# A change to a kernel

A Trainium2 kernel in Tile for eight cores. Each change is traced through the code before it is run; then its result is given, and at the end why.

## The reference

~~~python
import numpy as np
import jax
import jax.numpy as jnp
def _softmax(x, axis=-1):
    return jax.nn.softmax(x, axis=axis)
def _gelu(x):
    return jax.nn.gelu(x, approximate=True)
def _silu(x):
    return jax.nn.silu(x)
def _sigmoid(x):
    return jax.nn.sigmoid(x)
def _layernorm(x, axis=-1, eps=1e-05):
    m = jnp.mean(x, axis=axis, keepdims=True)
    v = jnp.var(x, axis=axis, keepdims=True)
    return (x - m) / jnp.sqrt(v + eps)
def _scatter_add(tgt, idx, src, axis=0):
    return tgt.at[idx].add(src)
def _segment_sum(src, seg, n):
    return jax.ops.segment_sum(src, seg, n)
kernel_name = 'mk_rec_standalone_d1_rec_r8_120f6f'
def setup_float32(seed: int=0):
    np.random.seed(seed)
    _w = jnp.asarray
    def _rec_inputs():
        import jax
        import jax.numpy as jnp
        _rk = jax.random.key(0)
        r_x = -0.000611745 + 1.00059 * jax.random.normal(jax.random.fold_in(_rk, 1), (2048, 39, 16), jnp.float32)
        return r_x
    r_x = _rec_inputs()
    def _L0_rec_setup():
        import jax, jax.numpy as jnp
        import numpy as np
        key = jax.random.key(0)
        k1, k2, k3 = jax.random.split(key, 3)
        B, M, D = (512, 39, 16)
        H = [128, 128]
        x = jax.random.normal(k1, (B, M, D), dtype=jnp.float32)
        W0 = jax.random.normal(k2, (1, M * M, H[0]), dtype=jnp.float32) * 0.05
        W1 = jax.random.normal(k3, (1, M * H[0], H[1]), dtype=jnp.float32) * 0.05
        return {'x': x, 'W0': W0, 'W1': W1}
    _L0_rec_all = _L0_rec_setup()
    _L0_rec_in = {k: v for k, v in _L0_rec_all.items() if k in ('W0', 'W1')}
    del _L0_rec_all
    return {'r_x': r_x, 'L0_rec_W0': _L0_rec_in['W0'], 'L0_rec_W1': _L0_rec_in['W1']}
def reference_float32(r_x, L0_rec_W0, L0_rec_W1):
    import jax
    import jax.numpy as jnp
    def _L0_rec_ref(x, W0, W1):
        import jax, jax.numpy as jnp
        import numpy as np
        m = x.shape[1]
        x0 = x
        xk = x
        outs = []
        for W in (W0, W1):
            Hk = xk.shape[1]
            Hn = W.shape[-1]
            Wr = W.reshape(m, Hk, Hn)
            xk = jnp.einsum('bid,bjd,ijh->bhd', x0, xk, Wr)
            outs.append(xk)
        result = jnp.concatenate(outs, axis=1)
        return jnp.sum(result, axis=-1)
    y = _L0_rec_ref(r_x, L0_rec_W0, L0_rec_W1)
    return y
_drawn_inputs = setup_float32
def setup_float32(seed=0):
    import zlib
    import numpy as np
    out = dict(_drawn_inputs(seed))
    spreads = {}
    factors = {}
    for name, (base, spread) in spreads.items():
        noise = np.random.default_rng([zlib.crc32(name.encode()), seed]).standard_normal(out[name].shape)
        drawn = base * np.exp(spread * noise) if base else spread * noise
        out[name] = jnp.asarray(drawn.astype(out[name].dtype))
    for name, factor in factors.items():
        out[name] = (out[name] * factor).astype(out[name].dtype)
    return out
def setup_inputs():
    return {k: jnp.asarray(v).astype(jnp.bfloat16) for k, v in setup_float32(0).items()}
def reference(**inputs):
    out = reference_float32(**{k: v.astype(jnp.float32) for k, v in inputs.items()})
    return jax.tree.map(lambda v: v.astype(jnp.bfloat16), out)
~~~

## The kernel

This version passes the check below.

~~~python
import numpy as np
import ml_dtypes
import concourse.bass as bass
from concourse import mybir
from concourse.replica_groups import get_cc_xor_peer_info
M = 39
SH = [(0, 0, 0), (1, 10, 19), (3, 18, 33), (16, 22, 28), (0, 7, None)]
PAIRS = [(0, 1), (0, 2), (1, 2), (0, 3), (1, 3), (2, 3), (0, 4)]
def input_shard_spec():
    return {"r_x": (("core_a", "core_b", "hbm"), None, None)}
def _consts():
    sel = np.zeros((2, 128, 5, 128), np.float32)
    for v in range(5):
        for k in range(3):
            if SH[v][k] is None:
                continue
            for i in range(M):
                src = (i + SH[v][k]) % M
                sel[0, src, v, k * M + i] = 1
                sel[1, M + src, v, k * M + i] = 1
    e39 = np.zeros((128, M), np.float32)
    for i in range(M):
        e39[i, i] = 1
    ident = np.eye(128, dtype=np.float32)
    mask = np.zeros((128, 2), np.float32)
    for p in range(128):
        mask[p, (p // 16) % 2] = 1
    blob = np.concatenate([sel[0, :, 0:2].reshape(128, 256), sel[1, :, 0:2].reshape(128, 256), sel[0, :, 2:5].reshape(128, 384), sel[1, :, 2:5].reshape(128, 384), e39, ident, np.zeros((128, 1), np.float32)], axis=1)
    idx = np.zeros((117, 14), np.uint32)
    for t, (u, v) in enumerate(PAIRS):
        for k in range(3):
            for i in range(M):
                if SH[v][k] is None or SH[u][k] is None:
                    continue
                p = (i + SH[u][k]) % M
                q = (i + SH[v][k]) % M
                idx[k * M + i, 2 * t] = p * M + q
                idx[k * M + i, 2 * t + 1] = q * M + p
    return blob.astype(ml_dtypes.bfloat16), idx, mask
def kernel(tc, ins, outs):
    nc = tc.nc
    with tc.manual_schedule():
        _body(tc, nc, ins, outs)
def _body(tc, nc, ins, outs):
    bf = mybir.dt.bfloat16
    f32 = mybir.dt.float32
    x, W0, W1, out = ins["r_x"], ins["L0_rec_W0"], ins["L0_rec_W1"], outs[0]
    blob, idxn, maskn = _consts()
    NB = blob.shape[1]
    cb = nc.inline_tensor(blob, name="cblob")
    ci = nc.inline_tensor(idxn, name="cidx")
    cm = nc.inline_tensor(maskn, name="cmask")
    KR = [117, 117, 117, 117, 117, 117, 78]
    TA = [0, 1, 2, 3, 4, 6, 5]
    TB = [0, 1, 2, 3, 5, 6, 4]
    POOLB = [5, 4]
    HWT = [1, 3, 6]
    A = nc.scalar.copy
    V = nc.vector.tensor_copy
    TT = ("T0", "T1", "T2", "T3")
    LL = ("L0", "L1", "L2", "L3")
    GM = ((0, 6), (6, 11), (11, 16))
    with tc.sbuf_pool(name="sb", bufs=1) as sb, tc.psum_pool(name="ps", bufs=1) as pp, \
            tc.tile_pool(name="dr", bufs=1, space=bass.MemoryType.DRAM) as dr:
        xsA = sb.tile([2 * M, 2, 512], bf, name="xsA")
        xsB = sb.tile([M, 128, 16], bf, name="xsB")
        xd = dr.tile([2 * M, 2048], bf, name="xd")
        cb0 = sb.tile([2 * M, 512], bf, name="cb0")
        cb1 = sb.tile([2 * M, 768], bf, name="cb1")
        cb2 = sb.tile([128, NB - 1280], bf, name="cb2")
        cit = sb.tile([128, 14], mybir.dt.uint32, name="cit")
        cmt = sb.tile([128, 2], f32, name="cmt")
        w0g = [sb.tile([128, 2, 128], bf, name=f"w0g{t}") for t in range(7)]
        w0s = [sb.tile([128, 128], bf, name=f"w0s{t}") for t in range(7)]
        w1 = [sb.tile([128, 13, 128], bf, name=f"w1_{p}") for p in range(3)]
        recv = [sb.tile([128, n, 256], bf, name=f"recv{k}") for k, n in enumerate((8, 3, 4))]
        ot = [sb.tile([128, 256], bf, name=f"ot{h}") for h in range(2)]
        warm = sb.tile([128, 512], bf, name="warm")
        scr = sb.tile([128, 8], bf, name="scr")
        XR = [117, 117, 117, 117, 78]
        XA = [sb.tile([128, 2048], bf, name=f"xA{v}") for v in range(5)]
        XB = [sb.tile([128, 2048], bf, name=f"xB{v}") for v in range(5)]
        Z = [[sb.tile([128, 2048], bf, name=f"z{t}h{h}") for t in range(7)] for h in range(2)]
        x1 = [[sb.tile([128, 4, 128], bf, name=f"x1h{h}k{k}") for k in range(4)] for h in range(2)]
        xb = [sb.tile([128, 16, 2, 40], bf, name=f"xb{h}") for h in range(2)]
        gs = [sb.tile([128, 40, 128], bf, name=f"gs{h}") for h in range(2)]
        def xtile(h, v, m):
            return (XA, XB)[h][v][:, m * 128:(m + 1) * 128]
        def load_xA(n):
            for g in range(2):
                b0 = 64 * n + 32 * g
                nc.sync.dma_start(out=xsA[g * M:(g + 1) * M, n].rearrange("p (b d) -> p b d", d=16), in_=x[b0:b0 + 32, :, :].rearrange("b i d -> i b d"))
        W0v = W0[0]
        def segs(t):
            for k, s in enumerate(SH[PAIRS[t][1]]):
                if s is None:
                    continue
                n = M - s
                if s == 0:
                    nc.sync.dma_start(out=w0g[t][0:M, 0], in_=bass.AP(W0v.tensor, W0v.offset, [[40 * 128, n], [1, 128]]))
                    continue
                nc.sync.dma_start(out=w0g[t][k * M:k * M + n], in_=bass.AP(W0v.tensor, W0v.offset + s * 128, [[40 * 128, n], [38 * s * 128, 2], [1, 128]]))
                if s:
                    nc.sync.dma_start(out=w0g[t][k * M + n:(k + 1) * M], in_=bass.AP(W0v.tensor, W0v.offset + n * 128, [[40 * 128, s], [38 * n * 128, 2], [1, 128]]))
        def xbload(v):
            nk = 3 if v < 4 else 2
            s0 = SH[v][0]
            st = SH[v][1] - SH[v][0]
            a = xd[:]
            nc.sync.dma_start(out=XB[v][0:nk * M], in_=bass.AP(a.tensor, a.offset + s0 * 2048, [[st * 2048, nk], [2048, M], [1, 2048]]))
        nc.sync.dma_start(out=cb0[:], in_=cb[0:2 * M, 0:512])
        load_xA(0)
        nc.sync.dma_start(out=cit[0:117], in_=ci[:, :])
        load_xA(1)
        nc.sync.dma_start(out=cb1[:], in_=cb[0:2 * M, 512:1280])
        nc.sync.dma_start(out=xsB[:], in_=x[128:256, :, :].rearrange("b i d -> i b d"))
        nc.sync.dma_start(out=cmt[:], in_=cm[:, :])
        nc.sync.dma_start(out=cb2[:], in_=cb[:, 1280:NB])
        segs(1)
        for k in range(2):
            nc.sync.dma_start(out=xd[k * M:(k + 1) * M], in_=xsB.rearrange("p b d -> p (b d)"))
        segs(3)
        xbload(0)
        xbload(1)
        segs(6)
        xbload(2)
        xbload(3)
        xbload(4)
        for p in range(3):
            nc.sync.dma_start(out=w1[p][:], in_=W1[0, 13 * 128 * p:13 * 128 * (p + 1)].rearrange("(i j) h -> j i h", j=128))
        nc.vector.memset(warm[:], 0.0)
        nc.gpsimd.memset(w0g[6][0:M, 1], 0.0)
        nc.scalar.copy(scr[:], warm[:, 0:8])
        for t in range(7):
            if t in HWT:
                continue
            for o in range(2):
                nc.gpsimd.indirect_dma_start(
                    out=w0g[t][0:117, o, :], out_offset=None, in_=W0[0],
                    in_offset=bass.IndirectOffsetOnAxis(ap=cit[0:117, 2 * t + o:2 * t + o + 1], axis=0))
        for h in range(2):
            for s in range(2):
                nc.gpsimd.tensor_copy(xb[h][:, :, s, 39:40], cmt[:, s:s + 1].unsqueeze(1).to_broadcast([128, 16, 1]))
        e39 = cb2[:, 0:39]
        ident = cb2[:, 39:167]
        def selw(v, g):
            c = (g * 256 + v * 128) if v < 2 else (g * 384 + (v - 2) * 128)
            return (cb0 if v < 2 else cb1)[:, c:c + 128]
        def bank(tag, nm):
            return pp.tile([128, 512], f32, name=nm, tag=tag)
        def selA(v, c, tag):
            n, g = c // 2, c % 2
            pt = bank(tag, f"psA{v}{c}")
            nc.tensor.matmul(pt[:], lhsT=selw(v, g), rhs=xsA[:, n], start=True, stop=True)
            return XA[v][0:XR[v], c * 512:(c + 1) * 512], pt[0:XR[v]]
        def zmul(h, t, eng, parts=1, which=None):
            u, v = PAIRS[t]
            r = KR[t]
            X = (XA, XB)[h]
            n = 2048 // parts
            for g in (range(parts) if which is None else (which,)):
                c = slice(g * n, (g + 1) * n)
                eng.tensor_mul(Z[h][t][0:r, c], X[u][0:r, c], X[v][0:r, c])
        def w0add(t):
            r = KR[t]
            nc.vector.tensor_add(w0s[t][0:r], w0g[t][0:r, 0], w0g[t][0:r, 1])
        def l1(h, pl, t):
            r = KR[t]
            T = (TA, TB)[h]
            for m in range(16):
                nc.tensor.matmul(pl[m // 4][:, (m % 4) * 128:(m % 4 + 1) * 128], lhsT=Z[h][t][0:r, m * 128:(m + 1) * 128], rhs=w0s[t][0:r],
                                 start=(t == T[0] and m % 4 == 0), stop=(t == T[-1]), skip_group_check=True)
        def x1ev(h, pl, engs):
            for k in range(4):
                engs[k](x1[h][k].rearrange("p a b -> p (a b)"), pl[k][:])
        def xt(h, tags):
            px = [bank(tags[k], f"px{h}{k}") for k in range(2)]
            for m in range(16):
                nc.tensor.matmul(px[m // 8][:, (m % 8) * M:(m % 8 + 1) * M], lhsT=xtile(h, 0, m)[0:117], rhs=e39[0:117], start=True, stop=True)
            for k in range(2):
                for s in range(2):
                    nc.scalar.mul(xb[h][:, 8 * k:8 * k + 8, s, 0:M], px[k][:, 0:312].rearrange("p (m i) -> p m i", i=M), cmt[:, s:s + 1])
        def gpass(h, k, tags, engs):
            m0, m1 = GM[k]
            nm = m1 - m0
            pg = [bank(tags[q], f"pg{h}{k}{q}") for q in range(4)]
            for m in range(m0, m1):
                for q in range(4):
                    nc.tensor.matmul(pg[q][:, (m - m0) * 80:(m - m0 + 1) * 80], lhsT=x1[h][m // 4][32 * q:32 * q + 32, m % 4],
                                     rhs=xb[h][32 * q:32 * q + 32, m].rearrange("p s i -> p (s i)"), start=True, stop=True)
            gv = gs[h].rearrange("p i (m q s) -> p q m s i", q=4, s=2)
            for q in range(4):
                engs[q](gv[:, q, m0:m1], pg[q][:, 0:80 * nm].rearrange("p (m s i) -> p m s i", s=2, i=40))
        def w1mm(po, h, i0, i1):
            for i in range(i0, i1):
                nc.tensor.matmul(po[:, 0:128], lhsT=gs[h][:, i], rhs=w1[i // 13][:, i % 13], start=(i == 0), stop=(i == M - 1))
        def r1mm(h, tag):
            pr = bank(tag, f"pr{h}")
            nc.tensor.matmul(pr[:, 0:128], lhsT=gs[h][:, M], rhs=ident, start=True, stop=True)
            A(ot[h][:, 0:128], pr[:, 0:128])
        pw = bank("L3", "pw")
        def dummy(n):
            for _ in range(n):
                nc.tensor.matmul(pw[:], lhsT=warm[:, 0:128], rhs=warm[:], start=True, stop=True)
        dummy(7)
        ev = {}
        for v, c, tag in ((0, 0, "T0"), (1, 0, "T1"), (0, 1, "T2"), (1, 1, "T3"), (0, 2, "L0"), (1, 2, "L1"), (0, 3, "L2"), (1, 3, "L3")):
            ev[v, c] = selA(v, c, tag)
        for c in range(4):
            A(*ev[0, c])
            (A if c == 2 else V)(*ev[1, c])
            if c == 1:
                zmul(0, 0, nc.vector, 2, 0)
        def sels(f, v, tags):
            es = [f(v, k, tags[k]) for k in range(4)]
            for e in es:
                A(*e)
        sels(selA, 2, TT)
        sels(selA, 3, LL)
        zmul(0, 0, nc.vector, 2, 1)
        w0add(0)
        plA = [bank(t, f"plA{t}") for t in TT]
        l1(0, plA, 0)
        zmul(0, 1, nc.vector, 2)
        w0add(1)
        l1(0, plA, 1)
        sels(selA, 4, LL)
        zmul(0, 2, nc.vector)
        w0add(2)
        l1(0, plA, 2)
        zmul(0, 5, nc.gpsimd)
        zmul(0, 3, nc.vector)
        w0add(3)
        l1(0, plA, 3)
        xt(0, LL[0:2])
        zmul(0, 4, nc.vector)
        w0add(4)
        l1(0, plA, 4)
        zmul(0, 6, nc.vector)
        w0add(6)
        w0add(5)
        l1(0, plA, 6)
        l1(0, plA, 5)
        for t in POOLB:
            zmul(1, t, nc.gpsimd)
        for t in TB:
            if t not in POOLB:
                zmul(1, t, nc.vector)
        x1ev(0, plA, (A, A, A, A))
        plB = [bank(t, f"plB{t}") for t in LL]
        l1(1, plB, TB[0])
        l1(1, plB, TB[1])
        gpass(0, 0, TT, (A, V, A, V))
        l1(1, plB, TB[2])
        l1(1, plB, TB[3])
        gpass(0, 1, TT, (A, V, A, V))
        l1(1, plB, TB[4])
        gpass(0, 2, TT, (A, V, A, V))
        xt(1, TT[2:4])
        l1(1, plB, TB[5])
        l1(1, plB, TB[6])
        x1ev(1, plB, (A, V, A, V))
        poA = bank("L0", "poA")
        gpass(1, 0, TT, (A, V, A, V))
        w1mm(poA, 0, 0, 12)
        gpass(1, 1, ("T0", "L1", "L2", "L3"), (A, V, A, A))
        w1mm(poA, 0, 12, 24)
        gpass(1, 2, ("T1", "T2", "T3", "T0"), (V, A, V, A))
        w1mm(poA, 0, 24, M)
        V(ot[0][:, 128:256], poA[:, 0:128])
        r1mm(0, "L2")
        r1mm(1, "L3")
        poB = bank("L1", "poB")
        w1mm(poB, 1, 0, M)
        A(ot[1][:, 128:256], poB[:, 0:128])
        ov = out[:, :].rearrange("(r h p) f -> h p r f", r=8, h=2)
        SG = {r: (1 if r < 4 else 2) for r in range(1, 8)}
        with tc.collective(replica_groups=[list(range(8))], shared_outs=[r[:] for r in recv], sems=3) as cc:
            for arm in tc.SwitchCoreId([mybir.EngineType.Pool, mybir.EngineType.SP], n=128):
                r = arm.logical % 8
                if r == 0:
                    cc.wait_entry_barrier(synchronizes=[t[:] for t in recv])
                    nc.sync.dma_start(out=ov[0, :, 0], in_=ot[0][:])
                    cc.wait_inc(cc.sems[0], 7 * 8, acquire=[recv[0][:]])
                    nc.sync.dma_start(out=ov[0, :, 1:8], in_=recv[0][:, 1:8])
                    nc.sync.dma_start(out=ov[1, :, 0], in_=ot[1][:])
                    cc.wait_inc(cc.sems[1], 3 * 8, acquire=[recv[1][:]])
                    nc.sync.dma_start(out=ov[1, :, 1:4], in_=recv[1][:, 0:3])
                    cc.wait_inc(cc.sems[2], 4 * 8, acquire=[recv[2][:]])
                    nc.sync.dma_start(out=ov[1, :, 4:8], in_=recv[2][:])
                else:
                    pi = get_cc_xor_peer_info(arm.logical, r, node_id_4=arm.node_id_4)
                    mask, n = 0, 0
                    for bit in range(16):
                        if (pi.peer_dma_mask >> bit) & 1 and n < 8:
                            mask |= 1 << bit
                            n += 1
                    k = SG[r]
                    for h, dst, sem in ((0, recv[0][:, r], cc.sems[0]), (1, recv[k][:, r - 1 if k == 1 else r - 4], cc.sems[k])):
                        cc.remote_dma(dst, ot[h][:], remote_sem=sem, pid=pi.peer_pid, routing_id=pi.peer_routing_id, dma_engine_mask=mask)
~~~

## The check

Each version is built for the chip and then run in the instruction-level simulator with its race detector on. The run must end, and the outputs must be finite and agree with the reference within bounds. A version can fail by a data race, a semaphore race, a deadlock, NaN or inf, wrong values, a read of memory that it has not written, or a refusal by the build. The simulator fills memory that was never written with NaN and refuses most reads of bytes that still belong to an earlier tile. Tile gives a tile its slot at its first write; tiles of one tag take their slots in the order in which the code first writes them, while other ready work may be reordered; a deadlock over slots is found when the kernel is built. The race detector takes semaphore waits and drains, with what follows from them, as order. Queue order serves between TensorE's matmuls and transposes, except in the row-tile case below; on another engine it does not order a compute instruction's write after an earlier compute instruction's read, whatever the distance. It also counts as data races, when nothing orders them, two engines on one PSUM bank and 32-partition quadrant, reads included; two matmuls from different row tiles of one tiling mode into one bank and quadrant; and two Pool instructions in which different Q7 cores both read or both write the same 16 partitions, the cores being counted from each operand's start partition. A wait on an engine's compute instruction covers its earlier compute instructions. Most reads of SBUF or PSUM bytes last written under another tensor's name are refused, padding included.

## Change 1, to the kernel above

~~~diff
--- before.py
+++ after.py
@@ -4,38 +4,42 @@
 from concourse import mybir
 from concourse.replica_groups import get_cc_xor_peer_info
 M = 39
-SH = [(0, 0, 0), (1, 10, 19), (3, 18, 33), (16, 22, 28), (0, 7, None)]
-PAIRS = [(0, 1), (0, 2), (1, 2), (0, 3), (1, 3), (2, 3), (0, 4)]
+SH = [(0, 0, 0), (1, 10, 19), (3, 18, 33), (16, 22, 28)]
+PAIRS = [(0, 1), (0, 2), (1, 2), (0, 3), (1, 3), (2, 3)]
 def input_shard_spec():
     return {"r_x": (("core_a", "core_b", "hbm"), None, None)}
+NX = 11
+EX = [7, 0, 0, None]
+L = M - NX
+U = [list(range(NX, M)) * 2, list(range(NX, M)) + [(i + 7) % M for i in range(NX, M)]]
+def _rows(v):
+    r = [(i + SH[v][k]) % M for k in range(3) for i in range(M)]
+    return r if EX[v] is None else r + list(range(EX[v], EX[v] + NX))
 def _consts():
-    sel = np.zeros((2, 128, 5, 128), np.float32)
-    for v in range(5):
-        for k in range(3):
-            if SH[v][k] is None:
-                continue
-            for i in range(M):
-                src = (i + SH[v][k]) % M
-                sel[0, src, v, k * M + i] = 1
-                sel[1, M + src, v, k * M + i] = 1
+    sel = np.zeros((2, 128, 4, 128), np.float32)
+    for v in range(4):
+        for r, src in enumerate(_rows(v)):
+            sel[0, src, v, r] = 1
+            sel[1, M + src, v, r] = 1
+    selu = np.zeros((128, 2, 128), np.float32)
+    for u in range(2):
+        for g in range(2):
+            for r, src in enumerate(U[u]):
+                selu[g * M + src, u, 64 * g + r] = 1
     e39 = np.zeros((128, M), np.float32)
     for i in range(M):
         e39[i, i] = 1
     ident = np.eye(128, dtype=np.float32)
-    mask = np.zeros((128, 2), np.float32)
+    mask = np.zeros((128, 3), np.float32)
     for p in range(128):
         mask[p, (p // 16) % 2] = 1
-    blob = np.concatenate([sel[0, :, 0:2].reshape(128, 256), sel[1, :, 0:2].reshape(128, 256), sel[0, :, 2:5].reshape(128, 384), sel[1, :, 2:5].reshape(128, 384), e39, ident, np.zeros((128, 1), np.float32)], axis=1)
-    idx = np.zeros((117, 14), np.uint32)
-    for t, (u, v) in enumerate(PAIRS):
-        for k in range(3):
-            for i in range(M):
-                if SH[v][k] is None or SH[u][k] is None:
-                    continue
-                p = (i + SH[u][k]) % M
-                q = (i + SH[v][k]) % M
-                idx[k * M + i, 2 * t] = p * M + q
-                idx[k * M + i, 2 * t + 1] = q * M + p
+        mask[p, 2] = 1 if p < 3 * M else 0
+    blob = np.concatenate([sel[0, :, 0:2].reshape(128, 256), sel[1, :, 0:2].reshape(128, 256), sel[0, :, 2:4].reshape(128, 256), sel[1, :, 2:4].reshape(128, 256), selu.reshape(128, 256), e39, ident, np.zeros((128, 1), np.float32)], axis=1)
+    idx = np.zeros((128, 14), np.uint32)
+    for t, (u, v) in enumerate(PAIRS[:6]):
+        for r, (p, q) in enumerate(zip(_rows(u), _rows(v))):
+            idx[r, 2 * t] = p * M + q
+            idx[r, 2 * t + 1] = q * M + p
     return blob.astype(ml_dtypes.bfloat16), idx, mask
 def kernel(tc, ins, outs):
     nc = tc.nc
@@ -50,7 +54,7 @@
     cb = nc.inline_tensor(blob, name="cblob")
     ci = nc.inline_tensor(idxn, name="cidx")
     cm = nc.inline_tensor(maskn, name="cmask")
-    KR = [117, 117, 117, 117, 117, 117, 78]
+    KR = [128, 117, 128, 117, 117, 117]
     TA = [0, 1, 2, 3, 4, 6, 5]
     TB = [0, 1, 2, 3, 5, 6, 4]
     POOLB = [5, 4]
@@ -69,7 +73,7 @@
         cb1 = sb.tile([2 * M, 768], bf, name="cb1")
         cb2 = sb.tile([128, NB - 1280], bf, name="cb2")
         cit = sb.tile([128, 14], mybir.dt.uint32, name="cit")
-        cmt = sb.tile([128, 2], f32, name="cmt")
+        cmt = sb.tile([128, 3], f32, name="cmt")
         w0g = [sb.tile([128, 2, 128], bf, name=f"w0g{t}") for t in range(7)]
         w0s = [sb.tile([128, 128], bf, name=f"w0s{t}") for t in range(7)]
         w1 = [sb.tile([128, 13, 128], bf, name=f"w1_{p}") for p in range(3)]
@@ -77,10 +81,11 @@
         ot = [sb.tile([128, 256], bf, name=f"ot{h}") for h in range(2)]
         warm = sb.tile([128, 512], bf, name="warm")
         scr = sb.tile([128, 8], bf, name="scr")
-        XR = [117, 117, 117, 117, 78]
-        XA = [sb.tile([128, 2048], bf, name=f"xA{v}") for v in range(5)]
-        XB = [sb.tile([128, 2048], bf, name=f"xB{v}") for v in range(5)]
-        Z = [[sb.tile([128, 2048], bf, name=f"z{t}h{h}") for t in range(7)] for h in range(2)]
+        XR = [128, 128, 128, 117]
+        XA = [sb.tile([128, 2048], bf, name=f"xA{v}") for v in range(4)]
+        XB = [sb.tile([128, 2048], bf, name=f"xB{v}") for v in range(4)]
+        XU = [[sb.tile([128, 1024], bf, name=f"xu{u}h{h}") for u in range(2)] for h in range(2)]
+        Z = [[sb.tile([128, 2048 if t < 6 else 1024], bf, name=f"z{t}h{h}") for t in range(7)] for h in range(2)]
         x1 = [[sb.tile([128, 4, 128], bf, name=f"x1h{h}k{k}") for k in range(4)] for h in range(2)]
         xb = [sb.tile([128, 16, 2, 40], bf, name=f"xb{h}") for h in range(2)]
         gs = [sb.tile([128, 40, 128], bf, name=f"gs{h}") for h in range(2)]
@@ -93,24 +98,33 @@
         W0v = W0[0]
         def segs(t):
             for k, s in enumerate(SH[PAIRS[t][1]]):
-                if s is None:
-                    continue
                 n = M - s
-                if s == 0:
-                    nc.sync.dma_start(out=w0g[t][0:M, 0], in_=bass.AP(W0v.tensor, W0v.offset, [[40 * 128, n], [1, 128]]))
-                    continue
                 nc.sync.dma_start(out=w0g[t][k * M:k * M + n], in_=bass.AP(W0v.tensor, W0v.offset + s * 128, [[40 * 128, n], [38 * s * 128, 2], [1, 128]]))
-                if s:
-                    nc.sync.dma_start(out=w0g[t][k * M + n:(k + 1) * M], in_=bass.AP(W0v.tensor, W0v.offset + n * 128, [[40 * 128, s], [38 * n * 128, 2], [1, 128]]))
+                nc.sync.dma_start(out=w0g[t][k * M + n:(k + 1) * M], in_=bass.AP(W0v.tensor, W0v.offset + n * 128, [[40 * 128, s], [38 * n * 128, 2], [1, 128]]))
+        def segs6():
+            for b in (0, 64):
+                nc.sync.dma_start(out=w0g[6][b:b + L, 0], in_=bass.AP(W0v.tensor, W0v.offset + 40 * NX * 128, [[40 * 128, L], [1, 128]]))
+                nc.sync.dma_start(out=w0g[6][b + L:b + L + 21], in_=bass.AP(W0v.tensor, W0v.offset + (40 * NX + 7) * 128, [[40 * 128, 21], [266 * 128, 2], [1, 128]]))
+                nc.sync.dma_start(out=w0g[6][b + L + 21:b + 2 * L], in_=bass.AP(W0v.tensor, W0v.offset + 32 * 128, [[40 * 128, 7], [38 * 32 * 128, 2], [1, 128]]))
         def xbload(v):
-            nk = 3 if v < 4 else 2
             s0 = SH[v][0]
             st = SH[v][1] - SH[v][0]
             a = xd[:]
-            nc.sync.dma_start(out=XB[v][0:nk * M], in_=bass.AP(a.tensor, a.offset + s0 * 2048, [[st * 2048, nk], [2048, M], [1, 2048]]))
+            nc.sync.dma_start(out=XB[v][0:3 * M], in_=bass.AP(a.tensor, a.offset + s0 * 2048, [[st * 2048, 3], [2048, M], [1, 2048]]))
+            if EX[v] is not None:
+                nc.sync.dma_start(out=XB[v][3 * M:128], in_=xd[EX[v]:EX[v] + NX])
+        def xuload():
+            a = xd[:]
+            for u in range(2):
+                for g in range(2):
+                    nc.sync.dma_start(out=XU[1][u][64 * g:64 * g + 2 * L], in_=bass.AP(a.tensor, a.offset + NX * 2048 + 1024 * g, [[7 * u * 2048, 2], [2048, L], [1, 1024]]))
+        nc.vector.memset(warm[:], 0.0)
+        nc.vector.memset(w0g[6][:], 0.0)
+        for u in range(2):
+            nc.vector.memset(XU[1][u][32:64], 0.0)
         nc.sync.dma_start(out=cb0[:], in_=cb[0:2 * M, 0:512])
         load_xA(0)
-        nc.sync.dma_start(out=cit[0:117], in_=ci[:, :])
+        nc.sync.dma_start(out=cit[:], in_=ci[:, :])
         load_xA(1)
         nc.sync.dma_start(out=cb1[:], in_=cb[0:2 * M, 512:1280])
         nc.sync.dma_start(out=xsB[:], in_=x[128:256, :, :].rearrange("b i d -> i b d"))
@@ -122,29 +136,27 @@
         segs(3)
         xbload(0)
         xbload(1)
-        segs(6)
         xbload(2)
+        segs6()
         xbload(3)
-        xbload(4)
+        xuload()
         for p in range(3):
             nc.sync.dma_start(out=w1[p][:], in_=W1[0, 13 * 128 * p:13 * 128 * (p + 1)].rearrange("(i j) h -> j i h", j=128))
-        nc.vector.memset(warm[:], 0.0)
-        nc.gpsimd.memset(w0g[6][0:M, 1], 0.0)
         nc.scalar.copy(scr[:], warm[:, 0:8])
         for t in range(7):
             if t in HWT:
                 continue
             for o in range(2):
                 nc.gpsimd.indirect_dma_start(
-                    out=w0g[t][0:117, o, :], out_offset=None, in_=W0[0],
-                    in_offset=bass.IndirectOffsetOnAxis(ap=cit[0:117, 2 * t + o:2 * t + o + 1], axis=0))
+                    out=w0g[t][0:KR[t], o, :], out_offset=None, in_=W0[0],
+                    in_offset=bass.IndirectOffsetOnAxis(ap=cit[0:KR[t], 2 * t + o:2 * t + o + 1], axis=0))
         for h in range(2):
             for s in range(2):
                 nc.gpsimd.tensor_copy(xb[h][:, :, s, 39:40], cmt[:, s:s + 1].unsqueeze(1).to_broadcast([128, 16, 1]))
         e39 = cb2[:, 0:39]
         ident = cb2[:, 39:167]
         def selw(v, g):
-            c = (g * 256 + v * 128) if v < 2 else (g * 384 + (v - 2) * 128)
+            c = g * 256 + (v % 2) * 128
             return (cb0 if v < 2 else cb1)[:, c:c + 128]
         def bank(tag, nm):
             return pp.tile([128, 512], f32, name=nm, tag=tag)
@@ -153,7 +165,14 @@
             pt = bank(tag, f"psA{v}{c}")
             nc.tensor.matmul(pt[:], lhsT=selw(v, g), rhs=xsA[:, n], start=True, stop=True)
             return XA[v][0:XR[v], c * 512:(c + 1) * 512], pt[0:XR[v]]
+        def selu(u, n, tag):
+            pt = bank(tag, f"psu{u}{n}")
+            nc.tensor.matmul(pt[:], lhsT=cb1[:, 512 + u * 128:640 + u * 128], rhs=xsA[:, n], start=True, stop=True)
+            return XU[0][u][:, n * 512:(n + 1) * 512], pt[:]
         def zmul(h, t, eng, parts=1, which=None):
+            if t == 6:
+                eng.tensor_mul(Z[h][6][0:64 + 2 * L], XU[h][0][0:64 + 2 * L], XU[h][1][0:64 + 2 * L])
+                return
             u, v = PAIRS[t]
             r = KR[t]
             X = (XA, XB)[h]
@@ -162,13 +181,24 @@
                 c = slice(g * n, (g + 1) * n)
                 eng.tensor_mul(Z[h][t][0:r, c], X[u][0:r, c], X[v][0:r, c])
         def w0add(t):
-            r = KR[t]
+            if t == 2:
+                nc.vector.scalar_tensor_tensor(w0s[t][:], w0g[t][:, 0], cmt[:, 2:3], w0g[t][:, 1], mybir.AluOpType.mult, mybir.AluOpType.add)
+                return
+            r = KR[t] if t < 6 else 64 + 2 * L
             nc.vector.tensor_add(w0s[t][0:r], w0g[t][0:r, 0], w0g[t][0:r, 1])
         def l1(h, pl, t):
-            r = KR[t]
             T = (TA, TB)[h]
-            for m in range(16):
-                nc.tensor.matmul(pl[m // 4][:, (m % 4) * 128:(m % 4 + 1) * 128], lhsT=Z[h][t][0:r, m * 128:(m + 1) * 128], rhs=w0s[t][0:r],
+            for j in range(16):
+                m = j
+                if t == 6:
+                    m = (j // 8) * 8 + (j % 2) * 4 + (j // 2) % 4 if h == 0 else (j % 2) * 8 + j // 2
+                    g, n = (m // 4 % 2, m // 8) if h == 0 else (m // 8, m // 4 % 2)
+                    rows = slice(64 * g, 64 * g + 2 * L)
+                    lhsT = Z[h][t][rows, n * 512 + (m % 4) * 128:n * 512 + (m % 4 + 1) * 128]
+                else:
+                    rows = slice(0, KR[t])
+                    lhsT = Z[h][t][rows, m * 128:(m + 1) * 128]
+                nc.tensor.matmul(pl[m // 4][:, (m % 4) * 128:(m % 4 + 1) * 128], lhsT=lhsT, rhs=w0s[t][rows],
                                  start=(t == T[0] and m % 4 == 0), stop=(t == T[-1]), skip_group_check=True)
         def x1ev(h, pl, engs):
             for k in range(4):
@@ -224,7 +254,9 @@
         zmul(0, 1, nc.vector, 2)
         w0add(1)
         l1(0, plA, 1)
-        sels(selA, 4, LL)
+        es = [selu(k % 2, k // 2, LL[k]) for k in range(4)]
+        for e in es:
+            A(*e)
         zmul(0, 2, nc.vector)
         w0add(2)
         l1(0, plA, 2)
@@ -256,8 +288,8 @@
         gpass(0, 1, TT, (A, V, A, V))
         l1(1, plB, TB[4])
         gpass(0, 2, TT, (A, V, A, V))
+        l1(1, plB, TB[5])
         xt(1, TT[2:4])
-        l1(1, plB, TB[5])
         l1(1, plB, TB[6])
         x1ev(1, plB, (A, V, A, V))
         poA = bank("L0", "poA")
~~~

### Trace

1. Hunks in order.
- `SH`/`PAIRS` lose entry 4 and pair (0, 4); `NX`, `EX`, `L`, `U`, `_rows` appear.
- `_consts`: 4-way `sel`, new `selu`, 3-column mask, 128-row `idx`.
- `KR` is now six entries; `cmt` is [128, 3]; `XR`, `XA`, `XB` have four entries; `XU` is new; `Z[h][6]` is 1024 wide.
- `segs` simplified; `segs6`, `xuload`, and an extra DMA in `xbload`; DVE memsets go ahead of the loads; a Pool memset is removed.
- Indirect gathers over `KR[t]` rows; new `selw` column; `selu`; `zmul`, `w0add` and `l1` branches.
- `selu` takes the LL tags that `selA(4)` had; `l1(1, plB, TB[5])` moves ahead of `xt(1, ...)`.

2. Coverage: is every unordered pair (i, j) still counted once? The six remaining tiles give differences 1, 10, 19; 3, 18, 6; 2, 8, 14; 16, 17, 11; 15, 12, 9; 13, 4, 5 (mod 39, up to sign). Missing are 0 and 7.
Rows 117..127 of tile 0 use `EX[0]=7`, `EX[1]=0`: pairs (i+7, i), i = 0..10. Tile 2 uses `EX[1]=EX[2]=0`: pairs (i, i), i = 0..10. Tile 6 has `U[0]` = 11..38 twice against 11..38 and then i+7, so i = 11..38 of both classes. Tile 1 has `KR` 117, so its extra rows stay unused. All 20 classes are complete.

3. Constants. `_rows(v)` has 128 entries for v = 0, 1, 2 and 117 for v = 3, which fits a 128-wide `sel`. The blob is 256·5 = 1280 columns, then 39+128+1. `cb1` takes 512:1280: `sel[0,2:4]` at 0, `sel[1,2:4]` at 256, `selu` at 512. `selw` gives `g * 256 + (v % 2) * 128`: v=3, g=1 is 384, correct. `selu` reads 512+128u to 640+128u, ending at 768. `cb2` keeps 168 columns and `e39`, `ident` keep their offsets.

4. Diagonal weights must enter once. In tile 2, rows 117+ gather p·39+p into both slots. `scalar_tensor_tensor(... cmt[:, 2:3] ... mult, add)` computes slot0·mask + slot1, with the mask 1 for p < 117 and 0 above, so the diagonal counts once and the others twice. All operands are SBUF from partition 0. `cmt` is loaded by `cm[:, :]` with three columns on both sides. The Trainium skill allows a [P, 1] scalar at its own dtype, so fp32 beside bf16 is legal.

5. `segs6`, rows b..b+27: W0 row 40·11, step 40, 28 rows: (i, i) for 11..38, slot 0 only; slot 1 stays zero from `memset(w0g[6][:], 0.0)`. Rows 28..48: 440+7 = 447 = 11·39+18, and 266 further is 713 = 18·39+11, correct; 21 rows reach i = 31. Rows 49..55: row 32 is (0, 32), the second slot is 32+1216 = 1248 = 32·39, correct; seven rows reach i = 38. Rows 56..63 remain zero. `w0add(6)` reads 0:120, all written. The DMAs overwrite memset bytes of one tile, an order Tile supplies.

6. XU for half 0. `xsA[:, n]` holds batches 64n+32g on partitions g·39+i. `selu[g * M + src, u, 64 * g + r]` puts group g on output rows 64g..64g+55; the other rows are exact zeros, and the whole bank is evacuated. In `l1`, h=0, m=0 gives g=0, n=0; m=4 gives g=1, n=0; m=13 gives g=1, n=1, column 512+128. Chunk c = m//4 = 2n+g, matching `selA`. No unwritten row reaches the multiply.

7. XU for half 1. The source starts at row 11, column 1024g; the second block starts at 11+7u and ends at row 45 when u=1. `xd` has 78 rows and stores x twice, so row 39+i is row i. Rows 56..63 come from `memset(XU[1][u][32:64])`; 32..55 are then rewritten by DMA. For u=0 the source step is 0; the Trainium skill permits a source to repeat. `zmul` reads 0:120, all covered. `l1` with h=1 uses g = m//8 and column (m//4 % 2)·512 + (m%4)·128, which is (m%8)·128: correct.

8. XB extras: `XB[v][3 * M:128]` is 11 rows from `xd[EX:EX+11]`, as in `_rows`. `zmul` for tiles 0 and 2 reads 128 rows of XA/XB 0, 1, 2, all 128 rows written. The gathers for t = 0, 2 read 128 rows of `cit`, which `cit[:]` loads whole. Tiles 4 and 5 use 117; t = 6 is in `HWT`, so `KR[6]` is never read. `segs` runs only on 1 and 3, whose shifts are nonzero and present.

9. Row tiles: K = 56 at partition 0 and at 64 occupies two different row tiles. Do both ever write one bank? The Trainium skill says different row tiles may not access one bank together. For h=0, j = 0, 1, 2, 3 gives m = 0, 4, 1, 5: bank 0 with g=0, bank 1 with g=1. j = 8, 9 gives m = 8, 12: bank 2 with g=0, bank 3 with g=1; j=15 is m=15, bank 3, g=1. For h=1, j = 0, 1 gives m = 0, 8: banks 0 (g=0) and 2 (g=1); j=8 is m=4, bank 1, g=0; j=15 is m=15, bank 3, g=1. Each bank sees one row tile, and the permutations visit all 16 m once. The neighbours in these banks, tiles 4 and 5 for h=0 and tiles 5 and 4 for h=1, use K = 117, a full-height mode, so no pair of row tiles of one mode meets; queue order serves.

10. Accumulation flags: `start` needs t == T[0] = 0 and m%4 == 0, so tile 6 never clears bits. Tile 0 still runs in m order, so each bank is cleared once by its first matmul and every later tile adds. Operands start at partitions 0 or 64 in both `Z` and `w0s`, and rows match (56 and 56).

11. Slots and order. `selu` takes L0..L3 once each and A evacuates all four, as `selA(4)` did; `xt(0)` follows. Moving `l1(1, plB, 6)` ahead of `xt(1)` changes no first write of a tag: plB is already open. Its input `Z[1][6]` is a DVE multiply traced before any gpass evacuation, and xuload depends on nothing in PE. Could SP waiting in `segs6` close a cycle? The memset is among DVE's first instructions and waits for nothing. No deadlock appears.

12. Remaining: the Pool memset of `w0g[6]` is replaced by DVE's, with every Pool operand of the changed ops starting at partition 0. `scr` reads `warm` after its moved memset. `xt` reads rows 0..116 against `e39`, zero past 38. SBUF shrinks: four 4096-byte tiles go, four 2048-byte tiles come, and two `Z` tiles halve. The collective is untouched.

13. No fault stands. The riskiest new access is the two 64-row tiles accumulating into the `l1` banks; `m = (j // 8) * 8 + (j % 2) * 4 + (j // 2) % 4 if h == 0 else (j % 2) * 8 + j // 2`, with the choice of g, keeps each bank on one row tile. Small residual doubt lies in the switch between full-height and 64-row matmuls on one bank. The forecast is a pass.

Verdict before the run: it passes the check (chance of passing: 86 in 100).

### Result

The version passed the check.

## Why change 1 passed

A near version gave wrong values:

~~~text
AssertionError: relative error 3.431986e-01 > 2e-2
assert 0.3431986289180206 < 0.02
~~~

From that version to this one:

~~~diff
--- before.py
+++ after.py
@@ -119,4 +119,8 @@
                 for g in range(2):
                     nc.sync.dma_start(out=XU[1][u][64 * g:64 * g + 2 * L], in_=bass.AP(a.tensor, a.offset + NX * 2048 + 1024 * g, [[7 * u * 2048, 2], [2048, L], [1, 1024]]))
+        nc.vector.memset(warm[:], 0.0)
+        nc.vector.memset(w0g[6][:], 0.0)
+        for u in range(2):
+            nc.vector.memset(XU[1][u][32:64], 0.0)
         nc.sync.dma_start(out=cb0[:], in_=cb[0:2 * M, 0:512])
         load_xA(0)
@@ -139,8 +143,4 @@
         for p in range(3):
             nc.sync.dma_start(out=w1[p][:], in_=W1[0, 13 * 128 * p:13 * 128 * (p + 1)].rearrange("(i j) h -> j i h", j=128))
-        nc.vector.memset(warm[:], 0.0)
-        nc.gpsimd.memset(w0g[6][:], 0.0)
-        for u in range(2):
-            nc.gpsimd.memset(XU[1][u][32:64], 0.0)
         nc.scalar.copy(scr[:], warm[:, 0:8])
         for t in range(7):
~~~

The place that could most easily break is the zero fill of tiles that DMAs then partly rewrite. The deciding rule is that accesses to the same bytes of a tile take effect in the order they are written, so a memset that also covers bytes which loads fill must be traced before those loads.

In the passing version `nc.vector.memset(w0g[6][:], 0.0)` and `nc.vector.memset(XU[1][u][32:64], 0.0)` stand ahead of every load. `segs6()` then fills slot 0 of rows 0..55 and 64..119 and slot 1 of the off-diagonal rows, and `xuload()` refills rows 32..55. Only the padding (rows 56..63, and in `w0g[6]` also 120..127) and the diagonal rows' slot 1 stay zero.

The near version traced those memsets, on Pool, after `segs6()` and `xuload()`. `w0g[6]` was cleared whole, so `w0add(6)` made zero weights and tile 6 added nothing in either half: the (i, i) and (i, i+7) terms for i = 11..38 vanished. Rows 32..55 of `XU[1]` were cleared too. All values stayed finite, hence `relative error 3.431986e-01` and no NaN or race. The move of `warm` has no part in this, and the engine change likely none; each edit alone is not run.

The two row tiles of `l1` stay in separate banks through the choice of `g` from `m`.

The trace in hindsight. The forecast was right. Steps 5 and 7 decided it: the zero fill comes first and the DMAs overwrite it, the order the near version reversed.

Step 12 is false in one count: "four 4096-byte tiles go". Only two go, `xA4` and `xB4` (2048 bf16 each). The four `XU` tiles add 8192 bytes and the two halved `Z` tiles save 4096, so the tiles shrink by 4096 bytes per partition, apart from the small growth of `cmt`; the conclusion stands.

Step 13's doubt about switching between full-height and 64-row matmuls on one bank is settled for the check by the pass; the chip is not run.

To carry over. When a change pads a tile with zeros and loads only part of it, check that the memset is traced before every load into those bytes; a later memset silently erases the data and gives finite wrong values.
